# A change to a kernel

A Trainium2 kernel in Tile. Each change is traced through the code before it is run; then its result is given, and at the end why.

## The inputs

From the reference program:

~~~python
kernel_name = 'mk_adj_resnorm_d4_adj_512_a36b6e'
~~~

The reference program's inputs, by name, type and shape:

~~~text
x: float32 [2708, 512]
adj: float32 [2708, 2708]
L1_gnn_W_sa: float32 [512, 512]
L1_gnn_a_sa: float32 [1, 1024]
L1_gnn_W_gcnb: float32 [512, 512]
L1_gnn_b_gcnb: float32 [512]
L1_gnn_Wa: float32 [1, 1024]
L1_gnn_ba: float32 [1]
L1_gnn_Wb: float32 [1, 1024]
L1_gnn_bb: float32 [1]
L2_gnn_weight: float32 [4, 512, 512]
L3_gnn_W: float32 [512, 512]
L3_gnn_b: float32 [512]
~~~

## The kernel

This version passes the check below.

~~~python
from contextlib import ExitStack
import concourse.bass as bass
import concourse.tile as tile
from concourse import mybir
from concourse._compat import with_exitstack
from concourse.masks import make_identity
F32 = mybir.dt.float32
BF = mybir.dt.bfloat16
AF = mybir.ActivationFunctionType
ALU = mybir.AluOpType
P = 128
EPS = 1e-5
NH = 1354
KT = 11
RANGES = [(0, 384), (384, 384), (768, 256), (1024, 330)]
RANGES0 = [(768, 256), (0, 384), (384, 384), (1024, 330)]
PLAIN = dict(P1=0, P7=1, P5=2, P6=3, P2=4, P4=5, P3=6)
FIRST = [("11", "B11", "a"), ("12", "B21", "a"), ("11", "B12", "b"), ("12", "B22", "b"),
         ("21", "B11", "c"), ("22", "B21", "c"), ("21", "B12", "d"), ("22", "B22", "d")]
STAT = dict(P1="B11", P7="T3", P5="T1", P6="T2", P2="B21", P4="T4", P3="B22")
MOV = dict(P1="11", P7="s3", P5="21", P6="11", P2="12", P4="22", P3="12")
RING = 44
NTMP = 12
def wt(k):
    return min(P, NH - k * P) if k < KT else P
@with_exitstack
def gnn_kernel(ctx: ExitStack, tc: tile.TileContext, x, adjT, w_sa, a_sa, w_gcn, b_gcn, wab, bab, w_hop, w_out,
               b_out, out):
    nc = tc.nc
    N, D = x.shape
    NT = 2 * KT
    DC = D // P
    HD = D // 2
    assert N == 2 * NH and D == 512
    const = ctx.enter_context(tc.tile_pool(name="const", bufs=1))
    feat = ctx.enter_context(tc.tile_pool(name="feat", bufs=1))
    pool = ctx.enter_context(tc.tile_pool(name="pool", bufs=1))
    small = ctx.enter_context(tc.tile_pool(name="small", bufs=6))
    psum = ctx.enter_context(tc.tile_pool(name="psum", bufs=1, space=bass.MemoryType.PSUM))
    dram = ctx.enter_context(tc.tile_pool(name="dram", bufs=1, space=bass.MemoryType.DRAM))
    ident = const.tile([P, P], F32, name="ident")
    make_identity(nc, ident)
    ones_bf = const.tile([P, P], BF, name="ones_bf")
    nc.vector.memset(ones_bf, 1.0)
    ones_f = const.tile([P, 1], F32, name="ones_f")
    nc.vector.memset(ones_f, 1.0)
    neg_half = const.tile([P, 1], F32, name="neg_half")
    nc.vector.memset(neg_half, -0.5)
    neg_s = const.tile([P, NT], F32, name="neg_s")
    neg_s01 = const.tile([P, NT], F32, name="neg_s01")
    g_col = const.tile([P, NT], F32, name="g_col")
    nc.vector.memset(g_col, 0.0)
    gate_x = const.tile([P, NT, 2], F32, name="gate_x")
    gate = const.tile([P, NT, 2], F32, name="gate")
    rcol = const.tile([P, NT, 2], F32, name="rcol")
    rdeg = const.tile([P, NT], F32, name="rdeg")
    wab_sb = const.tile([P, 2 * DC, 2], F32, name="wab_sb")
    bab_sb = const.tile([P, 2], F32, name="bab_sb")
    vmat = const.tile([P, DC, 4], F32, name="vmat")
    def feature(nm):
        return [dram.tile([wt(t % KT), D], F32, name=f"{nm}{t}", tag=f"{nm}{t}") for t in range(NT)]
    X1, XB, X2, Y0, Y1, Y2, X3 = (feature(nm) for nm in ("X1_", "XB_", "X2_", "Y0_", "Y1_", "Y2_", "X3_"))
    X0 = [x[h * NH + k * P : h * NH + k * P + wt(k), :] for h in range(2) for k in range(KT)]
    OUT = [out[h * NH + k * P : h * NH + k * P + wt(k), :] for h in range(2) for k in range(KT)]
    X2T, X3T, SROW, DROW = ({(R0, h): dram.tile([c, w], F32, name=f"{nm}{R0}_{h}", tag=f"{nm}{R0}_{h}")
                             for R0, w in RANGES for h in range(2)}
                            for nm, c in (("X2T", D), ("X3T", D), ("SR", 2), ("DR", 1)))
    def bcast(src, n):
        return bass.AP(tensor=src.tensor, offset=src.offset, ap=[[0, P], [1, n]])
    def ring_tile(nm):
        return pool.tile([P, 384], F32, name=nm, tag="ring", bufs=RING)
    def tmp(nm):
        return pool.tile([P, 384], F32, name=nm, tag="tmp", bufs=NTMP)
    def trans(nm):
        return pool.tile([P, 384], F32, name=nm, tag="ring", bufs=RING)
    def nat(nm):
        return pool.tile([P, D], F32, name=nm, tag="nat", bufs=7)
    def mask_tile():
        return pool.tile([P, 384], BF, name="mask", tag="mask", bufs=3)
    def bank(nm, shape=None):
        return psum.tile(shape or [P, D], F32, name=nm, tag="x", bufs=8)
    events = []
    def at(pos, fn):
        events.append((pos, len(events), fn))
    X = {}
    def feat_tile(s, k):
        if k < KT:
            return feat.tile([P, HD], F32, name=f"{s}_{k}", tag=f"{s}_{k}")
        return feat.tile([P, HD], F32, name=f"{s}_{k}", tag=f"e{k}_0")
    EXT = {"T3": (1, 0), "T1": (1, 1), "T2": (2, 0), "B21": (2, 1), "T4": (3, 0), "B22": (3, 1)}
    ext = {}
    def ext_tile(s, k):
        if s == "B11":
            return feat.tile([P, HD], F32, name=f"eB{k}", tag=f"eB{k}")
        i, half = EXT[s]
        if (k, i) not in ext:
            ext[k, i] = feat.tile([P, D], F32, name=f"e{k}_{i}", tag=f"e{k}_{i}")
        return ext[k, i][:, half * HD : (half + 1) * HD]
    def load_w(src, k):
        ts = []
        for c in range(DC):
            t = feat.tile([P, D], F32, name=f"w{k}_{c}", tag=f"e{k}_{c}")
            nc.scalar.dma_start(out=t, in_=src[c * P : (c + 1) * P, :])
            ts.append(t)
        return ts
    def new_x(s, k):
        X[s, k] = feat_tile(s, k) if k < KT else ext_tile(s, k)
        return X[s, k]
    b12 = {}
    def x_sums(k):
        w = wt(k)
        b = b12.pop(k)
        b11, b21, b22 = (X[s, k] for s in ("B11", "B21", "B22"))
        for d, i, j in (("T1", b, b11), ("T2", b22, "T1"), ("T4", b21, "T2"), ("T3", b22, b)):
            j = X[j, k] if isinstance(j, str) else j
            o = b if d == "T3" and ("B12", k) in X else new_x(d, k)
            nc.vector.tensor_tensor(o[:w], i[:w], j[:w], ALU.subtract)
        X.pop(("B12", k), None)
    def b12_tile(k):
        b12[k] = pool.tile([P, HD], F32, name="b12", tag="b12", bufs=3)
        return b12[k]
    def x_source(src, k):
        if k < KT:
            lo, hi = src[k], src[KT + k]
        else:
            e = (k - KT) * P
            lo, hi = src[0][e : e + P, :], src[0][HD + e : HD + e + P, :]
        return lo[:, :HD], lo[:, HD:], hi[:, :HD], hi[:, HD:]
    def x_load(src, k, s, eng):
        w = wt(k)
        q = x_source(src, k)[("B11", "B12", "B21", "B22").index(s)]
        t = b12_tile(k) if s == "B12" else new_x(s, k)
        eng.dma_start(out=t[:w], in_=q)
    def next_x(base, src, direct, sums=0.95, halves=0.50):
        for k in range(KT):
            late = (k * P) >= RANGES[-1][0]
            q = nc.gpsimd
            f = k / KT
            if not late:
                at(base - 5.8 + f, lambda k=k: x_load(src, k, "B11", q))
                at(base - 1.8 + f, lambda k=k: x_load(src, k, "B21", q))
                at(base - 0.8 + f, lambda k=k: x_load(src, k, "B22", q))
                at(base - 0.8 + f, lambda k=k: x_load(src, k, "B12", q))
                at(base - 0.4 + f, lambda k=k: x_sums(k))
            else:
                at(base + halves + 0.05 * (k - 8), lambda k=k: x_load(src, k, "B21", q))
                at(base + halves + 0.01 + 0.05 * (k - 8), lambda k=k: x_load(src, k, "B22", q))
                if not direct:
                    at(base + 0.3 + 0.1 * (k - 8), lambda k=k: x_load(src, k, "B11", q))
                    at(base + 0.31 + 0.1 * (k - 8), lambda k=k: x_load(src, k, "B12", q))
                at(base + sums + 0.03 * (k - 8), lambda k=k: x_sums(k))
    def next_ext(base, src):
        for k in (KT, KT + 1):
            def go(k=k):
                ext.clear() if k == KT else None
                for s in ("B11",):
                    x_load([src], k, s, nc.scalar)
            at(base + 0.2, go)
            def rest(k=k):
                for s in ("B22", "B12", "B21"):
                    x_load([src], k, s, nc.scalar)
                x_sums(k)
            at(base + 1.05 + 0.2 * (k - KT), rest)
    def sweep(base, nk, ranges, prep=None, extra=None, done=None, evac=None, ext_src=None, lead=0.0, first=False,
              late=None, sums=False):
        A, spare = {}, {}
        for r, (R0, n) in enumerate(ranges):
            plain = first and r == 0
            pb = base + 7 * r - plain
            ph = PLAIN
            ks = range(nk)
            def load(ij, k, R0=R0, n=n, r=r, plain=plain):
                hi, hj = int(ij[0]) - 1, int(ij[1]) - 1
                w = wt(k)
                if plain and ij == "22" and k >= KT - 8:
                    i = k - (KT - 8)
                    if i % 2 == 0:
                        spare[i // 2] = feat.tile([P, D], F32, name="aw", tag=f"e{KT + 1}_{i // 2}")
                    t = spare[i // 2][:, i % 2 * HD : i % 2 * HD + n]
                else:
                    t = ring_tile("a" + ij)
                if k < KT:
                    j0 = hj * NH + k * P
                    src = adjT[j0 : j0 + w, hi * NH + R0 : hi * NH + R0 + n]
                else:
                    e = hj * HD + (k - KT) * P
                    src = ext_src[R0, hi][e : e + P, :]
                nc.sync.dma_start(out=t[:w, :n], in_=src)
                A[r, ij, k] = t
            def prepare(ij, k, r=r, R0=R0, n=n):
                prep(r, R0, n, int(ij[0]) - 1, int(ij[1]) - 1, k, A[r, ij, k])
            def comb(dst, a, b, op, k, n=n, r=r, R0=R0):
                w = wt(k)
                if dst == "s3":
                    A[r, "s3", k] = ring_tile("s3")
                nc.vector.tensor_tensor(A[r, dst, k][:w, :n], A[r, a, k][:w, :n], A[r, b, k][:w, :n], op)
                if sums and (dst, a) in (("21", "21"), ("12", "12")):
                    add_run(R0, int(dst == "21"), n, w, A[r, dst, k])
            when = {"11": (-1.0, 1.0), "21": (-0.4, 1.0), "22": (0.5, 1.0), "12": (2.4, 1.0)}
            cw = {"s3": 0.3, "s1": 1.1, "s2": 2.1, "s4": 5.05}
            pw = {ij: (p + 0.3, f) for ij, (p, f) in when.items()}
            if plain:
                when = {"11": (-4.0, 0.2), "12": (-3.8, 0.2), "21": (-2.4, 0.4), "22": (-1.6, 0.4)}
                pw = {"11": (-0.9, 0.6), "12": (-0.3, 0.6), "21": (1.5, 1.5), "22": (3.0, 1.5)}
            for ij in ("11", "21", "22", "12"):
                for k in ks:
                    p, f = when[ij]
                    at(pb + p - lead + f * k / nk, lambda ij=ij, k=k, load=load: load(ij, k))
                    if prep is not None and k < KT:
                        p, f = pw[ij]
                        at(pb + p + f * k / nk, lambda ij=ij, k=k, prepare=prepare: prepare(ij, k))
            for k in ks if not plain else ():
                f = 0.75 * k / nk
                at(pb + cw["s3"] + f, lambda k=k, comb=comb: comb("s3", "11", "21", ALU.subtract, k))
                at(pb + cw["s1"] + f, lambda k=k, comb=comb: comb("21", "21", "22", ALU.add, k))
                at(pb + cw["s2"] + f, lambda k=k, comb=comb: comb("11", "21", "11", ALU.subtract, k))
                at(pb + cw["s4"] + f, lambda k=k, comb=comb: comb("12", "12", "11", ALU.subtract, k))
            B = {}
            def step(p, k, k0, k1, B=B, n=n, r=r):
                home, start = {"P1": ("u", 1), "P6": ("u", 0), "P7": ("c", 1), "P4": ("c", 0), "P5": ("d", 1),
                               "P3": ("d", 0), "P2": ("a", 1)}[p]
                w = wt(k)
                for c in range(2):
                    if k == k0 and start:
                        B[home, c] = bank("acc" + home)
                    nc.tensor.matmul(B[home, c][:, :n], X[STAT[p], k][:w, c * P : (c + 1) * P],
                                     A[r, MOV[p], k][:w, :n], start=bool(start and k == k0), stop=k == k1,
                                     skip_group_check=True)
            def plain_step(i, k, B=B, n=n, r=r):
                ij, st, home = FIRST[i]
                w = wt(k)
                for c in range(2):
                    if k == 0 and i % 2 == 0:
                        B[home, c] = bank("acc" + home)
                    nc.tensor.matmul(B[home, c][:, :n], X[st, k][:w, c * P : (c + 1) * P], A[r, ij, k][:w, :n],
                                     start=i % 2 == 0 and k == 0, stop=i % 2 == 1 and k == nk - 1)
            if plain:
                for i in range(8):
                    for k in ks:
                        at(pb + i + k / nk, lambda i=i, k=k, step=plain_step: step(i, k))
            for p, i in ph.items() if not plain else ():
                order = list(ks)
                pos = {k: i + k / nk for k in ks}
                if p == "P1" and r == 0 and late is not None:
                    order = [k for k in ks if not 8 <= k < KT] + [8, 9, 10]
                    pos.update({k: i + j / nk for j, k in enumerate(order)})
                    pos.update({k: i + late + 0.05 * (k - 8) for k in (8, 9, 10)})
                for k in ks:
                    at(pb + pos[k], lambda p=p, k=k, step=step, o=order: step(p, k, o[0], o[-1]))
            T = {}
            C = {}
            def copy_out(nm, home, T=T, B=B, n=n):
                for c in range(2):
                    T[nm, c] = tmp(nm)
                    nc.scalar.copy(T[nm, c][:, :n], B[home, c][:, :n])
            def add(nm, t, other, h, e, T=T, B=B, C=C, n=n):
                for c in range(2):
                    o = B[other, c] if len(other) == 1 else T[other, c]
                    d = T[t, c] if nm == t else tmp(nm)
                    nc.vector.tensor_tensor(d[:, :n], T[t, c][:, :n], o[:, :n], ALU.add)
                    T[nm, c] = d
                    if h is not None:
                        C[h, 2 * e + c] = d
            e = 1.02
            if plain:
                def whole(home, h, e, C=C, B=B, n=n):
                    for c in range(2):
                        C[h, 2 * e + c] = tmp("C")
                        nc.scalar.copy(C[h, 2 * e + c][:, :n], B[home, c][:, :n])
                for i, (home, h, e) in enumerate((("a", 0, 0), ("b", 0, 1), ("c", 1, 0), ("d", 1, 1))):
                    at(pb + 2 * i + 2.02, lambda a=(home, h, e), f=whole: f(*a))
            else:
                at(pb + ph["P1"] + e + (late or 0 if r == 0 else 0), lambda f=copy_out: f("P1c", "u"))
                at(pb + ph["P7"] + e, lambda f=copy_out: f("W", "c"))
                at(pb + ph["P5"] + e, lambda f=add: f("W", "W", "d", None, None))
                at(pb + ph["P6"] + e, lambda f=copy_out: f("U2", "u"))
                at(pb + ph["P6"] + e + 0.02, lambda f=add: f("W", "W", "U2", 1, 1))
                at(pb + ph["P2"] + e, lambda f=add: f("P1c", "P1c", "a", 0, 0))
                at(pb + ph["P4"] + e, lambda f=add: f("C21", "U2", "c", 1, 0))
                at(pb + ph["P3"] + e, lambda f=add: f("U2", "U2", "d", 0, 1))
            if extra is not None:
                extra(pb, r, R0, n, A)
            for h in (1, 0):
                ts = list(range(R0 // P, (R0 + n + P - 1) // P))
                last = r == len(ranges) - 1
                p0 = pb + (6.08 if h else 7.06) if not plain else pb + (8.08 if h else 4.08)
                done(p0, 0.12 if last and not h else 0.3, last, R0, n, h, C,
                     [(h * KT + k, k * P - R0, wt(k)) for k in ts])
    def layernorm(dsts, y, w, on_scalar=False):
        st = small.tile([P, 6], F32, name="st")
        nc.vector.bn_stats(st[:w], y[:w])
        mv = small.tile([P, 2], F32, name="mv")
        nc.vector.bn_aggr(mv[:w], st[:w])
        rstd = small.tile([P, 2], F32, name="rstd")
        nc.vector.tensor_scalar(rstd[:w, 0:1], mv[:w, 1:2], EPS, None, ALU.add)
        nc.gpsimd.tensor_tensor(rstd[:w, 1:2], rstd[:w, 0:1], neg_half[:w], ALU.pow)
        if on_scalar:
            nc.vector.scalar_tensor_tensor(rstd[:w, 0:1], mv[:w, 0:1], -1.0, rstd[:w, 1:2], ALU.mult, ALU.mult)
        for d, c0, c1 in dsts:
            if on_scalar:
                nc.scalar.activation(d[:w], y[:w, c0:c1], AF.Identity, bias=rstd[:w, 0:1], scale=rstd[:w, 1:2])
                continue
            nc.vector.tensor_scalar(d[:w], y[:w, c0:c1], mv[:w, 0:1], rstd[:w, 1:2], ALU.subtract, ALU.mult)
    def targets(t, direct, nm):
        if direct:
            k = t % KT
            return [(new_x("B11", k), 0, HD), (b12_tile(k), HD, D)]
        o = nat(nm)
        return [(o, 0, D)]
    def store(dst, dsts, w):
        for d, c0, c1 in dsts:
            nc.gpsimd.dma_start(out=dst[:, c0:c1], in_=d[:w])
    def cols(dsts, c):
        for d, c0, c1 in dsts:
            if c0 <= c * P < c1:
                return d[:, c * P - c0 : (c + 1) * P - c0]
    def untranspose(C, h, lo, w):
        ps = bank("ps_n")
        for c in range(DC):
            nc.tensor.transpose(ps[:w, c * P : (c + 1) * P], C[h, c][:, lo : lo + w], ident)
        return ps
    def transposed(dsts, w):
        ps = bank("ps_t", [P, DC, P])
        for c in range(DC):
            nc.tensor.transpose(ps[:, c, :w], cols(dsts, c)[:w], ident[:w, :w])
        t = pool.tile([P, DC, P], F32, name="xT", tag="xT", bufs=2)
        nc.scalar.copy(t[:, :, :w], ps[:, :, :w])
        return t
    def dense(lhs, wts, w):
        ps = bank("ps_d")
        for c in range(DC):
            nc.tensor.matmul(ps[:w], lhs(c), wts[c], start=c == 0, stop=c == DC - 1)
        return ps
    def fetch(src, nm="ld"):
        t = nat(nm)
        nc.sync.dma_start(out=t[: src.shape[0]], in_=src)
        return t
    def store_T(dst, xT, lo, w):
        nc.gpsimd.dma_start(out=dst[:, lo : lo + w].rearrange("(c p) i -> p c i", p=P), in_=xT[:, :, :w])
    S = [28.0 * s for s in range(8)]
    row, run, rd = {}, {}, {}
    cnt = {}
    def tiles_of(R0, n):
        return list(range(R0 // P, (R0 + n + P - 1) // P))
    def count_tile(R0, n, h, i, t=None, on_vector=False):
        w = wt(i % KT)
        if t is None:
            t = trans("cl")
            j0 = (i // KT) * NH + (i % KT) * P
            nc.sync.dma_start(out=t[:w, :n], in_=adjT[j0 : j0 + w, h * NH + R0 : h * NH + R0 + n])
        m = mask_tile()
        if on_vector:
            nc.vector.tensor_scalar(m[:w, :n], t[:w, :n], 0.0, None, ALU.is_gt)
        else:
            nc.scalar.activation(m[:w, :n], t[:w, :n], AF.Sign)
            nc.scalar.activation(m[:w, :n], m[:w, :n], AF.Relu)
        if i == 0:
            cnt[h] = bank("cnt", [P, 4])
        for j, q in enumerate(tiles_of(R0, n)):
            wq = wt(q)
            nc.tensor.matmul(cnt[h][:wq, j : j + 1], m[:w, q * P - R0 : q * P - R0 + wq], ones_bf[:w, 0:1],
                             start=i == 0 and j == 0, stop=i == NT - 1, skip_group_check=True)
    def count_row(R0, n, h):
        ts = tiles_of(R0, n)
        r = small.tile([P, 2, 4], F32, name="r", bufs=2)
        ps = cnt.pop(h)
        pr = bank("pr")
        if wt(ts[-1]) < P:
            nc.vector.memset(r[:, 0, :], 1.0)
        for j, q in enumerate(ts):
            nc.vector.tensor_scalar(r[: wt(q), 0, j : j + 1], ps[: wt(q), j : j + 1], 1.0, None, ALU.max)
        m = len(ts)
        nc.gpsimd.tensor_tensor(r[:, 1, :m], r[:, 0, :m], neg_half.to_broadcast([P, m]), ALU.pow)
        for j, q in enumerate(ts):
            w = wt(q)
            nc.tensor.transpose(pr[:, q * P - R0 : q * P - R0 + w], r[:w, 1, j : j + 1].to_broadcast([w, P]),
                                ident[:w, :w])
        row[R0, h] = ring_tile("row")
        nc.scalar.copy(row[R0, h][:, :n], pr[:, :n])
    def add_run(R0, h, n, w, t):
        if (R0, h) not in run:
            run[R0, h] = ring_tile("run")
            nc.vector.tensor_copy(run[R0, h][:, :n], t[:, :n])
        else:
            nc.vector.tensor_tensor(run[R0, h][:w, :n], run[R0, h][:w, :n], t[:w, :n], ALU.add)
    def prep0(r, R0, n, h, hj, k, a):
        w = wt(k)
        t = trans("s")
        nc.vector.scalar_tensor_tensor(t[:w, :n], a[:w, :n], 0.0, row[R0, h][:w, :n], ALU.is_gt, ALU.mult)
        nc.vector.tensor_tensor(a[:w, :n], a[:w, :n], t[:w, :n], ALU.add)
        if r == 0:
            add_run(R0, h, n, w, a)
    def run_sums(R0, n, h, after, quarters=True):
        ps = bank("rs", [P, 4])
        t = run[R0, h] if h and quarters else run.pop((R0, h))
        if quarters and h == 0:
            o = run.pop((R0, 1))
            nc.vector.tensor_tensor(t[:, :n], t[:, :n], o[:, :n], ALU.add)
        ts = list(range(R0 // P, (R0 + n + P - 1) // P))
        for i, k in enumerate(ts):
            nc.tensor.matmul(ps[: wt(k), i : i + 1], t[:, k * P - R0 : k * P - R0 + wt(k)], ones_f, start=True,
                             stop=True)
        r = small.tile([P, 4], F32, name="rd", bufs=4)
        for i, k in enumerate(ts):
            after(r[: wt(k), i : i + 1], ps[: wt(k), i : i + 1], h * KT + k, wt(k))
            rd[h * KT + k] = r[:, i : i + 1]
    def extra0(pb, r, R0, n, A):
        if r == 0:
            for h in range(2):
                for i in range(NT):
                    q = f"{h + 1}{i // KT + 1}"
                    at(pb + (-3.7 + 0.05 * i if h == 0 else 0.2 + 0.05 * i),
                       lambda h=h, i=i, q=q: count_tile(R0, n, h, i, A[0, q, i % KT], h == 0))
                at(pb + (-2.0 if h == 0 else 1.4), lambda h=h: count_row(R0, n, h))
        if r + 1 < len(RANGES0):
            R1, n1 = RANGES0[r + 1]
            for h, p in ((0, 1.0), (1, 3.8)):
                for i in range(NT):
                    at(pb + p + 2.5 * i / NT, lambda i=i, h=h: count_tile(R1, n1, h, i))
                at(pb + p + 2.55, lambda h=h: count_row(R1, n1, h))
        def inverse(o, s, t, w):
            nc.vector.reciprocal(o, s)
        at(pb + (6.0 if r else 2.5), lambda: run_sums(R0, n, 0, inverse, r > 0))
        at(pb + (2.6 if r else 4.9), lambda: run_sums(R0, n, 1, inverse, r > 0))
    def done0(p0, dp, last, R0, n, h, C, tiles):
        for i, (t, lo, w) in enumerate(tiles):
            got = {}
            def a(t=t, got=got):
                got["x"] = fetch(X0[t])
            def b(t=t, lo=lo, w=w, got=got):
                ps = untranspose(C, h, lo, w)
                y = got["x"]
                nc.vector.scalar_tensor_tensor(y[:w], ps[:w], rd[t][:w], y[:w], ALU.mult, ALU.add)
                o = targets(t, last and not h, "o")
                layernorm(o, y, w, not last)
                store(X1[t], o, w)
                got["o"] = o
            def c(w=w, got=got):
                got["xT"] = transposed(got["o"], w)
            def d(t=t, lo=lo, w=w, got=got):
                ps = bank("pg", [P, 4])
                for c in range(DC):
                    nc.tensor.matmul(ps[:w], got["xT"][:, c, :w], vmat[:, c, :], start=c == 0, stop=c == DC - 1)
                q = slice(t, t + 1)
                nc.vector.tensor_scalar(neg_s[:w, q], ps[:w, 1:2], -1.0, None, ALU.mult)
                nc.vector.tensor_scalar(neg_s01[:w, q], ps[:w, 1:2], -0.01, None, ALU.mult)
                nc.vector.tensor_tensor(gate_x[:w, t, :], ps[:w, 2:4], bab_sb[:w], ALU.add)
                s = small.tile([P, 2], F32, name="s")
                nc.vector.tensor_copy(s[:w, 0:1], ps[:w, 0:1])
                nc.vector.tensor_scalar(s[:w, 1:2], ps[:w, 0:1], 0.01, None, ALU.mult)
                nc.vector.tensor_tensor(g_col[:w, q], s[:w, 0:1], s[:w, 1:2], ALU.max)
                nc.vector.tensor_tensor(rcol[:w, t, :], g_col[:w, q].to_broadcast([w, 2]), s[:w], ALU.subtract)
                for m in range(2):
                    nc.gpsimd.dma_start(out=SROW[R0, h][m : m + 1, lo : lo + w].rearrange("a i -> i a"),
                                        in_=rcol[:w, t, m : m + 1])
            p = p0 + dp * i
            at(p - 0.3, a)
            at(p, b)
            at(p + 0.5, c)
            at(p + 0.65, d)
    def start0():
        ws = load_w(w_sa, KT)
        nc.scalar.dma_start(out=wab_sb, in_=wab)
        nc.scalar.dma_start(out=bab_sb, in_=bcast(bab, 2))
        y = nat("vy")
        for n in range(2):
            v = nat("va")
            nc.scalar.dma_start(out=v, in_=bcast(a_sa[:, n * D : (n + 1) * D], D))
            for c in range(DC):
                nc.vector.scalar_tensor_tensor(y, ws[c], 1.0, v, ALU.mult, ALU.mult,
                                               accum_out=vmat[:, c, n : n + 1])
        for c in range(DC):
            nc.vector.tensor_copy(vmat[:, c, 2:4], wab_sb[:, DC + c, :])
    def x0_load(k, s):
        if s == "B12":
            X["B12", k] = b12[k] = X["T3", k] = feat_tile("T3", k)
            nc.sync.dma_start(out=b12[k][: wt(k)], in_=x_source(X0, k)[1])
        else:
            x_load(X0, k, s, nc.scalar if s == "B11" else nc.sync)
    for k in range(KT):
        f = k / KT
        at(-5.0 + f, lambda k=k: x0_load(k, "B11"))
        at(-4.5 + 0.3 * f, lambda k=k: x0_load(k, "B21"))
        at(-4.0 + 0.3 * f, lambda k=k: x0_load(k, "B12"))
        at(-3.0 + 0.3 * f, lambda k=k: x0_load(k, "B22"))
        at(6.0 + 0.9 * f, lambda k=k: x_sums(k))
    at(2.6, start0)
    sweep(S[0], KT, RANGES0, prep=prep0, extra=extra0, done=done0, first=True, lead=0.3, sums=True)
    next_x(S[1], X1, True)
    W = {}
    vec = {}
    def start1():
        W[1] = load_w(w_gcn, KT)
        vec[1] = const.tile([P, D], F32, name="vec", tag="vec")
        nc.scalar.dma_start(out=vec[1], in_=bcast(b_gcn, D))
    at(S[1] - 1.0, start1)
    deg = {}
    def extra1(pb, r, R0, n, A):
        ts = list(range(R0 // P, (R0 + n + P - 1) // P))
        def go(ij, k):
            h = int(ij[0]) - 1
            w = wt(k)
            m = mask_tile()
            nc.vector.tensor_scalar(m[:w, :n], A[r, ij, k][:w, :n], 0.0, None, ALU.not_equal)
            first = ij == "11" and k == 0
            if first:
                deg[r] = bank("deg", [P, 8])
            for i, q in enumerate(ts):
                wq = wt(q)
                nc.tensor.matmul(deg[r][:wq, 4 * h + i : 4 * h + i + 1], m[:w, q * P - R0 : q * P - R0 + wq],
                                 ones_bf[:w, 0:1], start=first and i == 0, stop=True, skip_group_check=True)
        for ij, p in (("11", -0.6), ("21", 0.05), ("22", 0.9), ("12", 4.1)):
            for k in range(KT):
                at(pb + p + 0.8 * k / KT, lambda ij=ij, k=k: go(ij, k))
        def end():
            for h in range(2):
                for i, q in enumerate(ts):
                    wq = wt(q)
                    o = rdeg[:wq, h * KT + q : h * KT + q + 1]
                    nc.vector.tensor_scalar(o, deg[r][:wq, 4 * h + i : 4 * h + i + 1], 1.0, None, ALU.max)
                    nc.vector.reciprocal(o, o)
                    nc.gpsimd.dma_start(out=DROW[R0, h][0:1, q * P - R0 : q * P - R0 + wq].rearrange("a i -> i a"),
                                        in_=o)
        at(pb + 5.0, end)
    def done1(p0, dp, last, R0, n, h, C, tiles):
        for i, (t, lo, w) in enumerate(tiles):
            def b(t=t, lo=lo, w=w):
                pz = bank("pz", [P, 2])
                for c in range(DC):
                    nc.tensor.matmul(pz[:w], C[h, c][:, lo : lo + w], wab_sb[:, c, :], start=c == 0,
                                     stop=c == DC - 1)
                nc.vector.tensor_tensor(gate[:w, t, :], pz[:w], gate_x[:w, t, :], ALU.add)
                nc.scalar.activation(gate[:w, t, :], gate[:w, t, :], AF.Sigmoid)
                px = dense(lambda c: C[h, c][:, lo : lo + w], W[1], w)
                y = nat("y")
                nc.vector.tensor_tensor(y[:w], px[:w], vec[1][:w], ALU.add)
                nc.scalar.mul(y[:w], y[:w], gate[:w, t, 1:2])
                nc.gpsimd.dma_start(out=XB[t], in_=y[:w])
            at(p0 + dp * i, b)
    sweep(S[1], KT, RANGES, extra=extra1, done=done1, late=0.85)
    eps_col = const.tile([P, NT], F32, name="eps_col")
    def start2():
        W[2] = load_w(w_sa, KT + 1)
        nc.scalar.activation(eps_col, g_col, AF.Exp)
        nc.vector.tensor_scalar(eps_col, eps_col, 1e-5, None, ALU.mult)
    at(S[2] - 1.9, start2)
    def start2b():
        W[3] = load_w(w_hop[3], KT)
    at(S[2] + 2.5, start2b)
    def prep2(r, R0, n, h, hj, k, a):
        w = wt(k)
        t = hj * KT + k
        e, f = trans("e"), trans("f")
        nc.scalar.activation(e[:w, :n], row[R0, h][0][:w, :n], AF.Exp, bias=neg_s[:w, t : t + 1])
        nc.scalar.activation(f[:w, :n], row[R0, h][1][:w, :n], AF.Exp, bias=neg_s01[:w, t : t + 1])
        nc.vector.tensor_tensor(e[:w, :n], e[:w, :n], f[:w, :n], ALU.min)
        nc.vector.scalar_tensor_tensor(a[:w, :n], a[:w, :n], 0.0, e[:w, :n], ALU.not_equal, ALU.mult)
    def extra2(pb, r, R0, n, A):
        def rows(h):
            row[R0, h] = [ring_tile("row") for _ in range(2)]
            for m in range(2):
                nc.sync.dma_start(out=row[R0, h][m][:, :n], in_=bcast(SROW[R0, h][m : m + 1, :], n))
        def share(o, s, t, w):
            nc.vector.tensor_tensor(o, s, eps_col[:w, t : t + 1], ALU.add)
            nc.vector.reciprocal(o, o)
            nc.vector.tensor_tensor(o, o, gate[:w, t, 0:1], ALU.mult)
        at(pb - 1.6, lambda: rows(0))
        at(pb - 1.0, lambda: rows(1))
        at(pb + 6.0, lambda: run_sums(R0, n, 0, share))
        at(pb + 2.6, lambda: run_sums(R0, n, 1, share))
    def done2(p0, dp, last, R0, n, h, C, tiles):
        gots = []
        for i, (t, lo, w) in enumerate(tiles):
            got = {}
            gots.append(got)
            def a(t=t, got=got):
                got["xb"] = fetch(XB[t])
            def b(t=t, lo=lo, w=w, got=got):
                px = dense(lambda c: C[h, c][:, lo : lo + w], W[2], w)
                y = got["xb"]
                nc.vector.scalar_tensor_tensor(y[:w], px[:w], rd[t][:w], y[:w], ALU.mult, ALU.add)
            def c(t=t, w=w, got=got):
                nc.scalar.activation(got["xb"][:w], got["xb"][:w], AF.Sigmoid)
            def d(t=t, w=w, got=got):
                got["x1"] = fetch(X1[t])
                y = got["x1"]
                nc.vector.tensor_tensor(y[:w], y[:w], got["xb"][:w], ALU.add)
                layernorm([(y, 0, D)], y, w)
                nc.gpsimd.dma_start(out=X2[t], in_=y[:w])
            def e(lo=lo, w=w, got=got):
                xT = transposed([(got["x1"], 0, D)], w)
                store_T(X2T[R0, h], xT, lo, w)
                got["xT"] = xT
            def f(t=t, w=w, got=got):
                ps = dense(lambda c: got["xT"][:, c, :w], W[3], w)
                o = targets(t, last and not h, "y0")
                for tl, c0, c1 in o:
                    nc.scalar.copy(tl[:w], ps[:w, c0:c1])
                store(Y0[t], o, w)
            m = len(tiles)
            g = min(dp, 0.28)
            p = p0 + g * i
            q = p0 + g * m + 0.02 + 0.04 * i
            at(p - 0.3, a)
            at(p, b)
            at(q, c)
            at(q + 0.1, d)
            at(q + 0.32 + 0.6 * dp * i, e)
            at(q + 0.5 + 0.6 * dp * i, f)
    sweep(S[2], KT, RANGES, prep=prep2, extra=extra2, done=done2, lead=0.3, sums=True)
    def hop_done(dst):
        def done(p0, dp, last, R0, n, h, C, tiles):
            for i, (t, lo, w) in enumerate(tiles):
                def b(t=t, lo=lo, w=w):
                    ps = untranspose(C, h, lo, w)
                    o = targets(t, last and not h, "y")
                    for tl, c0, c1 in o:
                        nc.scalar.copy(tl[:w], ps[:w, c0:c1])
                    store(dst[t], o, w)
                at(p0 + dp * i, b)
        return done
    def done5(p0, dp, last, R0, n, h, C, tiles):
        for i, (t, lo, w) in enumerate(tiles):
            got = {}
            def a(t=t, got=got):
                got["x"] = fetch(X2[t])
            def b(t=t, lo=lo, w=w, got=got):
                ps = untranspose(C, h, lo, w)
                y = got["x"]
                nc.vector.tensor_tensor(y[:w], ps[:w], y[:w], ALU.add)
                o = targets(t, last and not h, "o")
                layernorm(o, y, w)
                store(X3[t], o, w)
                got["o"] = o
            def c(lo=lo, w=w, got=got):
                store_T(X3T[R0, h], transposed(got["o"], w), lo, w)
            p = p0 + dp * i
            at(p - 0.3, a)
            at(p, b)
            at(p + 0.5, c)
    for s, hop, src, done in ((3, 2, Y0, hop_done(Y1)), (4, 1, Y1, hop_done(Y2)), (5, 0, Y2, done5)):
        next_x(S[s], src, True, *((1.3, 0.95) if s == 3 else (0.95, 0.5)))
        next_ext(S[s], w_hop[hop])
        sweep(S[s], KT + 2, RANGES, done=done, ext_src=X2T, late=1.4 if s == 3 else 0.85)
    next_x(S[6], X3, True)
    def start6():
        W[6] = load_w(w_out, KT)
        vec[6] = const.tile([P, D], F32, name="vec", tag="vec")
        nc.scalar.dma_start(out=vec[6], in_=bcast(b_out, D))
    at(S[6] + 2.0, start6)
    def extra6(pb, r, R0, n, A):
        def rows(h):
            row[R0, h] = ring_tile("row")
            nc.sync.dma_start(out=row[R0, h][:, :n], in_=bcast(DROW[R0, h], n))
        for h in range(2):
            at(pb + 3.0, lambda h=h: rows(h))
    def done6(p0, dp, last, R0, n, h, C, tiles):
        def pre(c):
            t = trans("x3T")
            nc.sync.dma_start(out=t[:, :n], in_=X3T[R0, h][c * P : (c + 1) * P, :])
            y = C[h, c]
            nc.vector.tensor_tensor(y[:, :n], y[:, :n], t[:, :n], ALU.add)
            nc.vector.tensor_tensor(y[:, :n], y[:, :n], row[R0, h][:, :n], ALU.mult)
            nc.vector.tensor_tensor(y[:, :n], y[:, :n], t[:, :n], ALU.add)
        order = (2, 3, 0, 1) if h else (0, 1, 2, 3)
        early = {(1, 2): -2.0, (1, 3): -1.9, (0, 0): -2.0, (0, 1): -1.9}
        for j, c in enumerate(order):
            at(p0 + early.get((h, c), 0.01 * j), lambda c=c: pre(c))
        for i, (t, lo, w) in enumerate(tiles):
            got = {}
            def a(t=t, got=got):
                got["x"] = fetch(X3[t])
            def b(t=t, lo=lo, w=w, got=got):
                px = dense(lambda c: C[h, c][:, lo : lo + w], W[6], w)
                y = nat("y")
                nc.vector.tensor_tensor(y[:w], px[:w], vec[6][:w], ALU.add)
                nc.vector.scalar_tensor_tensor(y[:w], y[:w], 0.0, got["x"][:w], ALU.max, ALU.add)
                layernorm([(y, 0, D)], y, w)
                nc.sync.dma_start(out=OUT[t], in_=y[:w])
            p = p0 + 0.2 + dp * i
            at(p - 0.3, a)
            at(p, b)
    sweep(S[6], KT, RANGES, extra=extra6, done=done6, late=0.85)
    for _, _, fn in sorted(events, key=lambda e: e[:2]):
        fn()
def kernel(x, adj, L1_gnn_W_sa, L1_gnn_a_sa, L1_gnn_W_gcnb, L1_gnn_b_gcnb, L1_gnn_Wa, L1_gnn_ba, L1_gnn_Wb,
           L1_gnn_bb, L2_gnn_weight, L3_gnn_W, L3_gnn_b):
    import numpy as np
    import concourse.bacc as bacc
    from concourse.bass_utils import run_bass_kernel_spmd
    def arr(v):
        return np.asarray(v)
    host = {
        "x": arr(x),
        "adjT": arr(adj).T,
        "w_sa": arr(L1_gnn_W_sa),
        "a_sa": arr(L1_gnn_a_sa),
        "w_gcn": arr(L1_gnn_W_gcnb),
        "b_gcn": arr(L1_gnn_b_gcnb).reshape(1, -1),
        "wab": np.stack([arr(L1_gnn_Wa).reshape(-1, P), arr(L1_gnn_Wb).reshape(-1, P)]).transpose(2, 1, 0),
        "bab": np.concatenate([arr(L1_gnn_ba), arr(L1_gnn_bb)]).reshape(1, 2),
        "w_hop": arr(L2_gnn_weight),
        "w_out": arr(L3_gnn_W),
        "b_out": arr(L3_gnn_b).reshape(1, -1),
    }
    nc = bacc.Bacc("TRN2", target_bir_lowering=False, num_devices=1)
    arrays, args = {}, []
    for name, a in host.items():
        a = np.ascontiguousarray(a)
        arrays[f"in_{name}"] = a
        args.append(nc.dram_tensor(f"in_{name}", a.shape, mybir.dt.from_np(a.dtype), kind="ExternalInput").ap())
    args.append(nc.dram_tensor("out_0", host["x"].shape, F32, kind="ExternalOutput").ap())
    with tile.TileContext(nc) as tc:
        gnn_kernel(tc, *args)
    r = run_bass_kernel_spmd(nc, [arrays], core_ids=[0])
    return r.results[0]["out_0"]
~~~

## The check

Each version is built for the chip and then run in the instruction-level simulator with its race detector on. The run must end, and the outputs must be finite and agree with the reference within bounds. A version can fail by a data race, a semaphore race, a deadlock, NaN or inf, wrong values, a read of memory that it has not written, or a refusal by the build. The simulator fills memory that was never written with NaN and refuses most reads of bytes that still belong to an earlier tile. Tile gives a tile its slot at its first write; tiles of one tag take their slots in the order in which the code first writes them, while other ready work may be reordered; a deadlock over slots is found when the kernel is built. The race detector takes semaphore waits and drains, with what follows from them, as order. Queue order serves between TensorE's matmuls and transposes, except in the row-tile case below; on another engine it does not order a compute instruction's write after an earlier compute instruction's read, whatever the distance. It also counts as data races, when nothing orders them, two engines on one PSUM bank and 32-partition quadrant, reads included; two matmuls from different row tiles of one tiling mode into one bank and quadrant; and two Pool instructions in which different Q7 cores both read or both write the same 16 partitions, the cores being counted from each operand's start partition. A wait on an engine's compute instruction covers its earlier compute instructions. Most reads of SBUF or PSUM bytes last written under another tensor's name are refused, padding included.

## Change 1, to the kernel above

~~~diff
--- before.py
+++ after.py
@@ -14,13 +14,13 @@
 KT = 11
 RANGES = [(0, 384), (384, 384), (768, 256), (1024, 330)]
 RANGES0 = [(768, 256), (0, 384), (384, 384), (1024, 330)]
-PLAIN = dict(P1=0, P7=1, P5=2, P6=3, P2=4, P4=5, P3=6)
+PLAIN = dict(P1=0, P7=1, P5=2, P6=3, P4=4, P2=5, P3=6)
 FIRST = [("11", "B11", "a"), ("12", "B21", "a"), ("11", "B12", "b"), ("12", "B22", "b"),
          ("21", "B11", "c"), ("22", "B21", "c"), ("21", "B12", "d"), ("22", "B22", "d")]
 STAT = dict(P1="B11", P7="T3", P5="T1", P6="T2", P2="B21", P4="T4", P3="B22")
-MOV = dict(P1="11", P7="s3", P5="21", P6="11", P2="12", P4="22", P3="12")
-RING = 44
-NTMP = 12
+MOV = dict(P1="11", P7="s3", P5="21", P6="11", P2="12", P4="22", P3="11")
+RING = 45
+NTMP = 10
 def wt(k):
     return min(P, NH - k * P) if k < KT else P
 @with_exitstack
@@ -117,7 +117,7 @@
             nc.vector.tensor_tensor(o[:w], i[:w], j[:w], ALU.subtract)
         X.pop(("B12", k), None)
     def b12_tile(k):
-        b12[k] = pool.tile([P, HD], F32, name="b12", tag="b12", bufs=3)
+        b12[k] = pool.tile([P, HD], F32, name="b12", tag="b12", bufs=4)
         return b12[k]
     def x_source(src, k):
         if k < KT:
@@ -138,10 +138,10 @@
             f = k / KT
             if not late:
                 at(base - 5.8 + f, lambda k=k: x_load(src, k, "B11", q))
-                at(base - 1.8 + f, lambda k=k: x_load(src, k, "B21", q))
-                at(base - 0.8 + f, lambda k=k: x_load(src, k, "B22", q))
-                at(base - 0.8 + f, lambda k=k: x_load(src, k, "B12", q))
-                at(base - 0.4 + f, lambda k=k: x_sums(k))
+                at(base - 0.89 + f, lambda k=k: x_load(src, k, "B21", q))
+                at(base - 0.88 + f, lambda k=k: x_load(src, k, "B22", q))
+                at(base - 0.87 + f, lambda k=k: x_load(src, k, "B12", q))
+                at(base - 0.6 + f, lambda k=k: x_sums(k))
             else:
                 at(base + halves + 0.05 * (k - 8), lambda k=k: x_load(src, k, "B21", q))
                 at(base + halves + 0.01 + 0.05 * (k - 8), lambda k=k: x_load(src, k, "B22", q))
@@ -194,10 +194,10 @@
                 if dst == "s3":
                     A[r, "s3", k] = ring_tile("s3")
                 nc.vector.tensor_tensor(A[r, dst, k][:w, :n], A[r, a, k][:w, :n], A[r, b, k][:w, :n], op)
-                if sums and (dst, a) in (("21", "21"), ("12", "12")):
+                if sums and (dst, a) in (("21", "21"), ("11", "12")):
                     add_run(R0, int(dst == "21"), n, w, A[r, dst, k])
-            when = {"11": (-1.0, 1.0), "21": (-0.4, 1.0), "22": (0.5, 1.0), "12": (2.4, 1.0)}
-            cw = {"s3": 0.3, "s1": 1.1, "s2": 2.1, "s4": 5.05}
+            when = {"11": (-1.0, 1.0), "21": (-0.4, 1.0), "22": (0.75, 0.8), "12": (3.2, 1.0)}
+            cw = {"s3": 0.3, "s1": 1.25, "s2": 2.1, "s4": 4.3}
             pw = {ij: (p + 0.3, f) for ij, (p, f) in when.items()}
             if plain:
                 when = {"11": (-4.0, 0.2), "12": (-3.8, 0.2), "21": (-2.4, 0.4), "22": (-1.6, 0.4)}
@@ -214,7 +214,7 @@
                 at(pb + cw["s3"] + f, lambda k=k, comb=comb: comb("s3", "11", "21", ALU.subtract, k))
                 at(pb + cw["s1"] + f, lambda k=k, comb=comb: comb("21", "21", "22", ALU.add, k))
                 at(pb + cw["s2"] + f, lambda k=k, comb=comb: comb("11", "21", "11", ALU.subtract, k))
-                at(pb + cw["s4"] + f, lambda k=k, comb=comb: comb("12", "12", "11", ALU.subtract, k))
+                at(pb + cw["s4"] + f, lambda k=k, comb=comb: comb("11", "12", "11", ALU.subtract, k))
             B = {}
             def step(p, k, k0, k1, B=B, n=n, r=r):
                 home, start = {"P1": ("u", 1), "P6": ("u", 0), "P7": ("c", 1), "P4": ("c", 0), "P5": ("d", 1),
@@ -420,7 +420,7 @@
                 at(pb + p + 2.55, lambda h=h: count_row(R1, n1, h))
         def inverse(o, s, t, w):
             nc.vector.reciprocal(o, s)
-        at(pb + (6.0 if r else 2.5), lambda: run_sums(R0, n, 0, inverse, r > 0))
+        at(pb + (5.6 if r else 2.5), lambda: run_sums(R0, n, 0, inverse, r > 0))
         at(pb + (2.6 if r else 4.9), lambda: run_sums(R0, n, 1, inverse, r > 0))
     def done0(p0, dp, last, R0, n, h, C, tiles):
         for i, (t, lo, w) in enumerate(tiles):
@@ -485,7 +485,7 @@
         at(-3.0 + 0.3 * f, lambda k=k: x0_load(k, "B22"))
         at(6.0 + 0.9 * f, lambda k=k: x_sums(k))
     at(2.6, start0)
-    sweep(S[0], KT, RANGES0, prep=prep0, extra=extra0, done=done0, first=True, lead=0.3, sums=True)
+    sweep(S[0], KT, RANGES0, prep=prep0, extra=extra0, done=done0, first=True, sums=True)
     next_x(S[1], X1, True)
     W = {}
     vec = {}
@@ -509,7 +509,7 @@
                 wq = wt(q)
                 nc.tensor.matmul(deg[r][:wq, 4 * h + i : 4 * h + i + 1], m[:w, q * P - R0 : q * P - R0 + wq],
                                  ones_bf[:w, 0:1], start=first and i == 0, stop=True, skip_group_check=True)
-        for ij, p in (("11", -0.6), ("21", 0.05), ("22", 0.9), ("12", 4.1)):
+        for ij, p in (("11", -0.6), ("21", 0.05), ("22", 1.05), ("12", 3.6)):
             for k in range(KT):
                 at(pb + p + 0.8 * k / KT, lambda ij=ij, k=k: go(ij, k))
         def end():
@@ -566,7 +566,7 @@
             nc.vector.tensor_tensor(o, o, gate[:w, t, 0:1], ALU.mult)
         at(pb - 1.6, lambda: rows(0))
         at(pb - 1.0, lambda: rows(1))
-        at(pb + 6.0, lambda: run_sums(R0, n, 0, share))
+        at(pb + 5.6, lambda: run_sums(R0, n, 0, share))
         at(pb + 2.6, lambda: run_sums(R0, n, 1, share))
     def done2(p0, dp, last, R0, n, h, C, tiles):
         gots = []
@@ -607,7 +607,7 @@
             at(q + 0.1, d)
             at(q + 0.32 + 0.6 * dp * i, e)
             at(q + 0.5 + 0.6 * dp * i, f)
-    sweep(S[2], KT, RANGES, prep=prep2, extra=extra2, done=done2, lead=0.3, sums=True)
+    sweep(S[2], KT, RANGES, prep=prep2, extra=extra2, done=done2, sums=True)
     def hop_done(dst):
         def done(p0, dp, last, R0, n, h, C, tiles):
             for i, (t, lo, w) in enumerate(tiles):
@@ -663,7 +663,7 @@
             nc.vector.tensor_tensor(y[:, :n], y[:, :n], row[R0, h][:, :n], ALU.mult)
             nc.vector.tensor_tensor(y[:, :n], y[:, :n], t[:, :n], ALU.add)
         order = (2, 3, 0, 1) if h else (0, 1, 2, 3)
-        early = {(1, 2): -2.0, (1, 3): -1.9, (0, 0): -2.0, (0, 1): -1.9}
+        early = {(1, 2): -2.0, (1, 3): -1.9, (0, 0): -1.0, (0, 1): -0.95}
         for j, c in enumerate(order):
             at(p0 + early.get((h, c), 0.01 * j), lambda c=c: pre(c))
         for i, (t, lo, w) in enumerate(tiles):
@@ -683,6 +683,13 @@
     sweep(S[6], KT, RANGES, extra=extra6, done=done6, late=0.85)
     for _, _, fn in sorted(events, key=lambda e: e[:2]):
         fn()
+    last = {}
+    for i in nc.cur_bb.bb.instructions:
+        if i.engine in last:
+            tc.add_manual_dep(i, last[i.engine].name,
+                              mybir.DependencyInfo(mybir.DependencyClass.NoSync, mybir.DependencyReason.DATA),
+                              reason="order of the list")
+        last[i.engine] = i
 def kernel(x, adj, L1_gnn_W_sa, L1_gnn_a_sa, L1_gnn_W_gcnb, L1_gnn_b_gcnb, L1_gnn_Wa, L1_gnn_ba, L1_gnn_Wb,
            L1_gnn_bb, L2_gnn_weight, L3_gnn_W, L3_gnn_b):
     import numpy as np
~~~

### Trace

1. The hunks, in order.
 - `PLAIN`: P4 moves to 4 and P2 to 5.
 - `MOV["P3"]` becomes "11"; `RING` 44→45, `NTMP` 12→10; b12 `bufs` 3→4.
 - `next_x`: B21, B22, B12 and sums move to -0.89, -0.88, -0.87, -0.6.
 - `comb`: s4 goes into "11", and the run-sum test follows it.
 - `when`/`cw`: "22", "12", s1 and s4 times move.
 - `run_sums` h=0 moves 6.0→5.6; `lead` is dropped in sweeps 0 and 2; the mask times in `extra1` and `early` in `done6` move.
 - A closing loop adds NoSync edges per engine.

2. s4 algebra. `comb("11", "12", "11", ALU.subtract, k)` gives 12 − s2, stored over s2. Who still needs s2? P6 only, at 3+k/nk, traced before s4 at 4.3+0.75k/nk (k=10 of 11: 3.91 against 4.98). P3 reads "11" at 6+k/nk, after s4. P2 reads "12" at 5+k/nk, and "12" now stays raw, as P2 wants. The values are the same as before.

3. Is "12" ready for s4? Load k=10 is at 3.2+0.91=4.11; prep is at 3.5+0.91=4.41; s4 is at 4.98. For k=0 the times are 3.2, 3.5, 4.3. For nk=13, k=12, load is 4.12 and s4 4.99. For "22": load 0.75, prep 1.05, s1 1.25 at k=0; 1.48, 1.78, 1.93 at k=10. P5 at 2+k/nk follows s1. s3 at 0.3+0.75f follows prep of "21" at -0.1+f (0.98 against 0.81 at k=10).

4. Run sums. The test is now `(dst, a) in (("21", "21"), ("11", "12"))`. s2 is ("11","21") and is not matched. s4 adds into run[0], ending at 4.98; `run_sums` h=0 at 5.6 adds run[1], giving 11+12. `done` for h=0 reads rd at 7.06 or later. The masks in `extra1` read "12" at 3.6+0.0727k after load 3.2+0.0909k, and "22" at 1.05 after 0.75; `end` at 5.0 follows 4.33.

5. Evacuation. c carries P7+P4 and its add is at 5.02; a is added at 6.02; d at 7.02. h=1 starts at 6.08 and needs C21 (5.02) and W (4.04). `early` (0,0) is 7.06−1.0=6.06, just after 6.02, and (0,1) is 6.11. (1,2) is 4.08 after 4.04. Left at −2.0, (0,0) would have found no entry in C; the diff moves it. P6, P4 and P3 still use start=0 on banks already started by P1, P7, P5.

6. Feature slots, one per tag. In the last range, P2 reads B21 at base−2+f and the new B21 load is at base−0.89+f. P3 reads B22 at base−1+f and the load is at −0.88+f. P4 reads T4 at −3+f and `x_sums` rewrites it at −0.6+f. Each write follows its last old reader in the list.

7. b12. Load to sum is 0.27, under three steps of 1/11: three live at once. Sum k=7 is at base+0.036, before `targets` makes b12 for k=8 at base+0.06. In sweep 3 the late sums wait until 1.3 while `rest` makes the ext ones at 1.05 and 1.25: k=8, 9, 10 plus one is four, which `bufs=4` holds.

8. Strict engine order: can a slot wait on a later instruction of the same engine? The list itself is a possible schedule wherever live tiles fit.
 - Ring, nk=13, at t=1.488: "11" 13, "21" 13, "22" 13, s3 6 left: 45 of 45. At 1.365: 13+13+11+8=45.
 - Ring in sweep 2 at 1.486: 33+5, four rows, one run, e and f: 45.
 - tmp: P1c, W, U2, C21 make 8 of 10; the next P1c at 8.02 follows the last `done` users.
 - nat peaks at 7 of 7 in `done2`'s last range, around base+0.04 to 0.12.

9. PSUM, eight banks. Sweep 1 at 3: u, c, d and deg give 7. Sweep 0 at 3.55: u, c, d, then cnt handed over to pr, at most 8. At 5: c, d, a and cnt or deg give 7. P2's later start eases the old demand, when u, c, d, a and deg met at 4.

10. One place that exceeds its slots in list order is `rest` at S[3]+1.05: it loads into e11 tags by `nc.scalar.dma_start`, while W[3] is still read by `dense` in `f` at 1.052 and 1.164. ACT then stalls on PE. Does PE need ACT first? The xT copies are at 0.76, 0.872 and 0.984, before the stall. PE runs f1, P7 k=1 and 2, and f2; banks are u 2, c 2 and two ps_d, 6 of 8. T3 for k<3 was summed near base−0.6, and s3 ended at 0.99 on DVE. PE reaches 1.164, W[3] frees, ACT goes on.

11. The edges: `tc.add_manual_dep(i, last[i.engine].name, ...)` points from the later to the earlier instruction, so all follow program order and form no cycle with data edges. NoSync adds no wait. Whether such an edge could displace an existing synced one on the same pair is not shown; the Trainium skill states (VectorE, the DRAIN) that a same-engine read-after-write needs its semaphore, so that would matter. The printed lines add edges and remove none.

12. Space: ring +1536 B, tmp −3072 B, b12 +1024 B: −512 B per partition. The new operands are fp32 SBUF on DVE; an add takes at most one PSUM input, as the Trainium skill's PSUM page demands.

13. Dropping `lead` moves loads to −1.0 with prep at −0.7; the plain range loads "11" from −4.0 and counts from −3.7+0.05i, so no read precedes its load.

14. Weighing: the values agree, and the tight places (45 ring slots, four b12, `early` at 6.06) fit exactly. The riskiest access is the e11 reload under fixed ACT order, closed by the xT copy at 0.984 before 1.05. The remaining doubt is the builder's treatment of the added edges. The forecast is a pass.

Verdict before the run: it passes the check (chance of passing: 77 in 100).

### Result

The version passed the check.

## Why change 1 passed

A near version deadlocked:

~~~text
DeadlockException: Deadlock detected!
Tile b12_4571 (needed by I-4572, InstDMACopy from kernel.py::133) is waiting for a slot of tag 'b12' (without tag= or offset=, a tile's tag is its name) of pool 'pool' (bufs=3); all of that tag's slots are held by b12_4507, b12_4535, b12_4551.
If the tiles on a line above must be live at the same time, raise bufs= for their tag or give some of them another tag.
  line 720, in kernel: with tile.TileContext(nc) as tc:
~~~

From that version to this one:

~~~diff
--- before.py
+++ after.py
@@ -20,6 +20,6 @@
 STAT = dict(P1="B11", P7="T3", P5="T1", P6="T2", P2="B21", P4="T4", P3="B22")
 MOV = dict(P1="11", P7="s3", P5="21", P6="11", P2="12", P4="22", P3="11")
-RING = 44
-NTMP = 12
+RING = 45
+NTMP = 10
 def wt(k):
     return min(P, NH - k * P) if k < KT else P
@@ -118,5 +118,5 @@
         X.pop(("B12", k), None)
     def b12_tile(k):
-        b12[k] = pool.tile([P, HD], F32, name="b12", tag="b12", bufs=3)
+        b12[k] = pool.tile([P, HD], F32, name="b12", tag="b12", bufs=4)
         return b12[k]
     def x_source(src, k):
@@ -139,8 +139,8 @@
             if not late:
                 at(base - 5.8 + f, lambda k=k: x_load(src, k, "B11", q))
-                at(base - 0.9 + f, lambda k=k: x_load(src, k, "B21", q))
-                at(base - 0.8 + f, lambda k=k: x_load(src, k, "B22", q))
-                at(base - 0.8 + f, lambda k=k: x_load(src, k, "B12", q))
-                at(base - 0.4 + f, lambda k=k: x_sums(k))
+                at(base - 0.89 + f, lambda k=k: x_load(src, k, "B21", q))
+                at(base - 0.88 + f, lambda k=k: x_load(src, k, "B22", q))
+                at(base - 0.87 + f, lambda k=k: x_load(src, k, "B12", q))
+                at(base - 0.6 + f, lambda k=k: x_sums(k))
             else:
                 at(base + halves + 0.05 * (k - 8), lambda k=k: x_load(src, k, "B21", q))
@@ -197,6 +197,6 @@
                 if sums and (dst, a) in (("21", "21"), ("11", "12")):
                     add_run(R0, int(dst == "21"), n, w, A[r, dst, k])
-            when = {"11": (-1.0, 1.0), "21": (-0.4, 1.0), "22": (0.5, 1.0), "12": (3.2, 1.0)}
-            cw = {"s3": 0.3, "s1": 1.1, "s2": 2.1, "s4": 4.3}
+            when = {"11": (-1.0, 1.0), "21": (-0.4, 1.0), "22": (0.75, 0.8), "12": (3.2, 1.0)}
+            cw = {"s3": 0.3, "s1": 1.25, "s2": 2.1, "s4": 4.3}
             pw = {ij: (p + 0.3, f) for ij, (p, f) in when.items()}
             if plain:
@@ -510,5 +510,5 @@
                 nc.tensor.matmul(deg[r][:wq, 4 * h + i : 4 * h + i + 1], m[:w, q * P - R0 : q * P - R0 + wq],
                                  ones_bf[:w, 0:1], start=first and i == 0, stop=True, skip_group_check=True)
-        for ij, p in (("11", -0.6), ("21", 0.05), ("22", 0.9), ("12", 3.6)):
+        for ij, p in (("11", -0.6), ("21", 0.05), ("22", 1.05), ("12", 3.6)):
             for k in range(KT):
                 at(pb + p + 0.8 * k / KT, lambda ij=ij, k=k: go(ij, k))
~~~

The tight place is tag `b12` under the added per-engine order.

In the near version B12 is loaded at `base - 0.8 + f` and summed at `base - 0.4 + f`. With base 28, load k=4 stands at 27.564 and `x_sums(1)` at 27.691. Between them, at 27.68, tile i=2 of `done0` runs `layernorm`, whose `nc.gpsimd.tensor_tensor(..., ALU.pow)` must follow the stalled Pool load. The Vector normalisation needs that pow and precedes `x_sums(1)`, which must free a slot for k=4. That closes the cycle.

The pairing is likely, not named by the message. The id gaps 28, 16, 20 match an event count between loads k=1, 2, 3 and 4, so the holders are k=1 to 3. The order loop is not among the differing lines, so both versions carry it. The starting kernel had the same B12 load and sum times and `bufs=3` without that loop; freedom to reorder is the likely reason that it passed.

Here the loads are at `base - 0.87 + f` and the sums at `base - 0.6 + f`: `x_sums(0)` at 27.4 precedes load k=3 at 27.403, so three slots suffice for these loads in list order. `bufs=4` adds one, and covers sweep 3, where k=8, 9, 10 meet k=12 at S+1.25, before the sums from 1.3.

The rule, from code and message: where each engine's order is fixed, a load must not wait for a slot freed behind work that needs a later instruction of the load's own engine.

The trace in hindsight. The forecast was right. Step 7 decided it: 0.27 against 3/11 = 0.2727 gives three live tiles, and sweep 3 gives four. The ring counts of 45 in step 8, the times in steps 3 to 5 and the −512 bytes in step 12 recount correctly.

Step 8 asked the right question about waits within one engine, but did not apply it to the Pool pow of `layernorm`. Step 14 ranked the e11 reload above the tag where the near version broke. Step 11 left open whether an added edge could displace a synced one, on builder lines not printed; the pass settles that for this build and its race detector, not for the chip.

To carry over. When a change fixes each engine's order, count the live tiles of every tag in list order; where a load exceeds `bufs`, check whether the work that frees a slot stands behind an instruction that needs the loading engine.
